# A change to a kernel

A Trainium2 kernel in raw Bass. Each change is traced through the code before it is run; then its result is given, and at the end why.

## The inputs

From the reference program:

~~~python
kernel_name = 'mk_gnn_resnorm_d1_gnn_r64_e00aa3'
~~~

The reference program's inputs, by name, type and shape:

~~~text
x: float32 [20000, 512]
src: int32 [5000]
dst: int32 [5000]
L0_gnn_Wl0: float32 [512, 512]
L0_gnn_bl0: float32 [512]
L0_gnn_Wr0: float32 [512, 512]
L0_gnn_g0: float32 [512]
L0_gnn_b0: float32 [512]
L0_gnn_Wl1: float32 [512, 512]
L0_gnn_bl1: float32 [512]
L0_gnn_Wr1: float32 [512, 512]
L0_gnn_g1: float32 [512]
L0_gnn_b1: float32 [512]
L0_gnn_Wl2: float32 [512, 512]
L0_gnn_bl2: float32 [512]
L0_gnn_Wr2: float32 [512, 512]
L0_gnn_g2: float32 [512]
L0_gnn_b2: float32 [512]
L0_gnn_a_prelu: float32 [1]
~~~

## The kernel

This version passes the check below. Parts that the changes do not touch are left out, as marked.

~~~python
from contextlib import ExitStack
import numpy as np
import concourse.bass as bass
from concourse import mybir
P = 128
ALU = mybir.AluOpType
ACT = mybir.ActivationFunctionType
F32 = mybir.dt.float32
F32R = mybir.dt.float32r
I32 = mybir.dt.int32
I16 = mybir.dt.int16
L = 3
TG = 4
UG = L * TG
EPS = 1e-5
FAR = 65536.0
def reach(eng, sem, count):
    if isinstance(count, int) and count <= 0:
        return
    eng.wait_ge(sem, count)
def build_program(nc, x, src, dst, Wl, bl, Wr, g, b, a_prelu, ident_in, edge_no_in, row_select_in,
                  dst_pad_in, src_pad_in, out):
    N, D = x.shape
    E = src.shape[0]
    KC = D // P
    GROUP = TG * P
    NG = N // GROUP
    REST = N - NG * GROUP
    ET = -(-E // P)
    EP = ET * P
    AB = 4
    assert N < 2 ** 15 and D == 512 and NG % 2 == 1 and NG >= 5 and 0 < REST <= P and ET % AB == 0 and ET >= 2 * AB
    NU = UG * NG
    UNITS = NU + L
    h_dram = [nc.dram_tensor(f"h{l + 1}_scratch", [N, D], F32).ap() for l in range(L - 1)]
    dst_dram = nc.dram_tensor("dst_padded", [EP + 2], I32).ap()
    src_dram = nc.dram_tensor("src_padded", [EP], I32).ap()
    with ExitStack() as ctx:
        def sb(name, shape, dt=F32):
            return ctx.enter_context(nc.sbuf_tensor(name, shape, dt))
        def sem(name):
            return ctx.enter_context(nc.semaphore(name))
        w_hi = [sb(f"w_hi{i}", [P, KC, D], F32R) for i in range(2 * L)]
        w_lo = [sb(f"w_lo{i}", [P, KC, D], F32R) for i in range(2 * L)]
        bias2 = sb("bias2", [2, L, D], F32R)
        ones2 = sb("ones2", [2, P], F32R)
        gain = sb("gain", [P, L, D])
# ... lines 48 to 55 left out
        hT_hi = [sb(f"hT_hi{i}", [P, KC, P], F32R) for i in range(2)]
        hT_lo = [sb(f"hT_lo{i}", [P, KC, P], F32R) for i in range(2)]
        y = [sb(f"y{i}", [P, D]) for i in range(2)]
        neg = [sb(f"neg{i}", [P, D]) for i in range(2)]
        stats = [sb(f"stats{i}", [P, 6]) for i in range(2)]
        mv = [sb(f"mv{i}", [P, 2]) for i in range(2)]
# ... lines 62 to 69 left out
        rows_of = sb("rows_of", [P, ET, 3], I32)
        rcount = sb("rcount", [P, ET])
        dst_col = sb("dst_col", [P, ET])
        gather_rows = [sb(f"gather_rows{i}", [P, 2], I32) for i in range(AB)]
        scatter_rows = [sb(f"scatter_rows{i}", [P, 1], I32) for i in range(AB)]
        dense_only = ExitStack()
        rest_x, rest_h1, rest_h2, rest_out = [
            dense_only.enter_context(nc.sbuf_tensor(f"rest_{name}", [P, D], F32)) for name in ("x", "h1", "h2", "out")]
        ps = [ctx.enter_context(nc.psum_tensor(f"ps{i}", [P, D], F32)) for i in range(8)]
        ps_t, ps_z, ps_a, ps_s = ps[0:2], ps[2:4], ps[4:6], ps[6:8]
        passed = {e: sem(f"passed_{e}") for e in ("dve", "pool")}
        stage = [o_sb[0], o_sb[1], h_sb[0], h_sb[1]]
        WORDER = [("r", l) for l in range(L)] + [("l", l) for l in range(L)]
        DIAGONAL = [("r", l) for l in range(1, L)]
        x_in = [sem(f"x_in{i}") for i in range(2)]
        def group_view(dram, first_row):
            return dram[bass.ds(first_row, GROUP), :].rearrange("(p j) d -> p j d", j=TG)
        with ExitStack() as sctx:
            def ssb(name, shape, dt=F32):
                return sctx.enter_context(nc.sbuf_tensor(name, shape, dt))
            def ssem(name):
                return sctx.enter_context(nc.semaphore(name))
# ... lines 92 to 123 left out
            with nc.Block() as block:
                @block.sync
                def _(sp):
                    def load_weight(i):
                        side, l = WORDER[i]
                        w = (Wr if side == "r" else Wl)[l]
                        if i >= 4:
                            sp.wait_ge(w_turned, KC * (i - 3))
                        sp.dma_start(stage[i % 4][:], w.rearrange("(c p) k -> p c k", p=P)).then_inc(w_in[i % 4], 16)
                    sp.dma_start(ident[:], ident_in).then_inc(ident_in_sem, 16)
# ... lines 134 to 155 left out
                    sp.dma_start(slope[:], a_prelu.rearrange("(a c) -> a c", a=1).to_broadcast([P, 1])).then_inc(slope_in, 16)
                    sp.dma_start(x_sb[0][:], group_view(x, 0)).then_inc(x_in[0], 16)
                    for l in range(L):
                        sp.dma_start(gain[:, l, :], g[l].rearrange("(a d) -> a d", a=1).to_broadcast([P, D])).then_inc(affine_in, 16)
                        sp.dma_start(shift[:, l, :], b[l].rearrange("(a d) -> a d", a=1).to_broadcast([P, D])).then_inc(affine_in, 16)
                    sp.wait_ge(affine_in, 2 * 16 * L)
                @block.tensor
                def _(pe):
                    def turn_weight(i):
                        pe.wait_ge(w_in[i % 4], 16 * (i // 4 + 1))
                        if WORDER[i] in DIAGONAL:
                            pe.wait_ge(w_diag, DIAGONAL.index(WORDER[i]) + 1)
                        for k in range(KC):
                            n = KC * i + k
                            if n >= len(w_banks):
                                pe.wait_ge(w_low, n - len(w_banks) + 1)
                            for c in range(KC):
                                mm = pe.transpose(w_banks[n % len(w_banks)][:, c * P:(c + 1) * P],
                                                  stage[i % 4][:, c, k * P:(k + 1) * P], ident[:])
                            mm.then_inc(w_turned, 1)
# ... lines 176 to 189 left out
                @block.scalar
                def _(act):
                    for i in range(2 * L):
                        if i == 4:
                            act.wait_ge(const_in, 16 * (1 + L))
                            for l in range(L):
                                nc.scalar.copy(bias2[:, l, :], bias_raw[l]).then_inc(bias_high, 1)
                        for k in range(KC):
                            n = KC * i + k
                            act.wait_ge(w_turned, n + 1)
                            nc.scalar.copy(w_hi[i][:, k, :], w_banks[n % len(w_banks)][:]).then_inc(w_high, 1)
                @block.gpsimd
                def _(pool):
# ... lines 203 to 216 left out
                    def split_low(i):
                        for k in range(KC):
                            n = KC * i + k
                            dve.wait_ge(w_high, n + 1)
                            nc.vector.tensor_tensor(w_lo[i][:, k, :], w_banks[n % len(w_banks)][:],
                                                    w_hi[i][:, k, :].bitcast(F32), ALU.subtract).then_inc(w_low, 1)
                    step = [0]
                    def then(ins):
                        step[0] += 1
                        ins.then_inc(prep, 1)
                        dve.wait_ge(prep, step[0])
# ... lines 228 to 274 left out
        z_ready = sem("z_ready")
        stat_done = sem("stat_done")
        mv_done = sem("mv_done")
        gained = sem("gained")
        veps_done = sem("veps_done")
        rstd_done = sem("rstd_done")
        scaled = sem("scaled")
        shifted = sem("shifted")
        parted = sem("parted")
        h_done = sem("h_done")
        summed = sem("summed")
        ostat_done = sem("ostat_done")
        omv_done = sem("omv_done")
        oveps_done = sem("oveps_done")
        orstd_done = sem("orstd_done")
        omean_done = sem("omean_done")
# ... lines 291 to 294 left out
        LAST_UNITS = L * (TG + 1)
        class Unit:
            def __init__(self, half, par, k):
                while k < 0:
                    half, par, k = (half, 0, k + UG) if par else (half - 1, 1, k + UG)
                while k >= UG and not self.is_last(half, par):
                    half, par, k = (half + 1, 0, k - UG) if par else (half, 1, k - UG)
                self.half, self.par, self.k = half, par, k
                self.tiles = TG + 1 if self.is_last(half, par) else TG
                self.l, self.j = k // self.tiles, k % self.tiles
                self.group = 2 * half + par
                self.base = 2 * UG * half + UG * par
                self.no = self.base + k
                self.ring = k % 2
            @staticmethod
            def is_last(half, par):
                return isinstance(half, int) and 2 * half + par == NG - 1
            def exists(self):
                return not isinstance(self.no, int) or 0 <= self.no < UNITS
            def source(self):
                if self.j == TG:
                    return rest_x[:] if self.l == 0 else rest_h[self.l - 1][:]
                return x_sb[self.par][:, self.j, :] if self.l == 0 else h_sb[self.l - 1][:, self.j, :]
            def target(self):
                if self.j == TG:
                    return rest_h[self.l][:] if self.l < L - 1 else rest_out[:]
                return h_sb[self.l][:, self.j, :] if self.l < L - 1 else o_sb[self.par][:, self.j, :]
        class Output:
            def __init__(self, half, par, j):
                self.j, self.ring = j, j % 2
                self.no = 2 * TG * half + TG * par + j
                last = Unit.is_last(half, par)
                self.units = 2 * UG * half + UG * par + (L - 1) * (TG + last) + j + 1
                self.o = rest_out[:] if j == TG else o_sb[par][:, j, :]
                self.x = rest_x[:] if j == TG else x_sb[par][:, j, :]
        def slots(half, par):
            return LAST_UNITS + 5 if Unit.is_last(half, par) else UG
        def output_steps(half, par, k, sum0=None, sum1=None, whole_sum=None, stats_=None, root=None, norm=None):
            prev = Unit(half, par, -UG)
            if whole_sum and Unit.is_last(half, par):
# ... lines 335 to 337 left out
            for step, back in ((norm, 3), (root, 2), (stats_, 2), (sum1, 1), (sum0, 0)):
# ... lines 339 to 346 left out
                elif back > 1:
                    j = k - back - (L - 1) * (TG + 1) - 1
                    if 0 <= j <= TG:
                        step(Output(half, par, j))
        def all_groups(eng, group):
            group(0, 0)
            with eng.Fori(0, (NG - 3) // 2) as i:
                group(i, 1)
                group(i + 1, 0)
            group((NG - 3) // 2, 1)
            group((NG - 1) // 2, 0)
        def sync_dense(sp):
            def load_x(half, par, group):
                sp.dma_start(x_sb[par][:], group_view(x, GROUP * group)).then_inc(x_in[par], 16)
            def group(half, par):
                u = Unit(half, par, 0)
                sp.wait_ge(h_done, u.no + TG)
                sp.dma_start(group_view(h_dram[0], GROUP * u.group), h_sb[0][:]).then_inc(h_stored[0], 16)
                if not (isinstance(half, int) and u.group == 0):
                    prev = Unit(half, par, -UG)
                    sp.wait_ge(summed, TG * u.group)
                    if not (isinstance(half, int) and u.group == NG - 1):
                        load_x(prev.half, prev.par, u.group + 1)
                    sp.wait_ge(o_done, TG * u.group)
                    sp.dma_start(group_view(out, GROUP * prev.group), o_sb[prev.par][:]).then_inc(o_stored[prev.par], 16)
                sp.wait_ge(h_done, u.no + u.tiles + TG)
                sp.dma_start(group_view(h_dram[1], GROUP * u.group), h_sb[1][:]).then_inc(h_stored[1], 16)
            load_x(0, 1, 1)
            sp.dma_start(rest_x[0:REST], x[NG * GROUP:N, :]).then_inc(rest_in, 16)
            all_groups(sp, group)
            for l in range(L - 1):
                sp.wait_ge(h_done, NU - UG + (TG + 1) * (l + 1))
                sp.dma_start(h_dram[l][NG * GROUP:N, :], rest_h[l][0:REST]).then_inc(h_stored[l], 16)
            sp.wait_ge(o_done, TG * NG)
            sp.dma_start(group_view(out, GROUP * (NG - 1)), o_sb[(NG - 1) % 2][:]).then_inc(o_stored[(NG - 1) % 2], 16)
            sp.wait_ge(o_done, TG * NG + 1)
            sp.dma_start(out[NG * GROUP:N, :], rest_out[0:REST]).then_inc(o_stored[NG % 2], 16)
            for l in range(L - 1):
                sp.wait_ge(h_stored[l], 16 * (NG + 1))
            sp.wait_ge(o_stored[0], 16 * (-(-NG // 2)))
            sp.wait_ge(o_stored[1], 16 * (NG // 2 + 1))
        def mm3(pe, acc, aT_hi, aT_lo, w, start, stop, chunks=range(KC)):
            for k in chunks:
                for a, ww in ((aT_hi, w_hi[w]), (aT_hi, w_lo[w]), (aT_lo, w_hi[w])):
                    mm = pe.matmul(acc[:], a[:, k, :], ww[:, k, :], start=start, stop=stop and k == KC - 1 and a is aT_lo)
                    start = False
            return mm
        def tensor_dense(pe):
            def turn(u):
                if u.j == TG and u.l == 0:
                    pe.wait_ge(rest_in, 16)
                elif u.l == 0:
                    pe.wait_ge(x_in[u.par], 16 * (u.half + 1))
                else:
                    pe.wait_ge(h_done, u.no - u.tiles + 1)
                reach(pe, low, u.no - 1)
                for k in range(KC):
                    mm = pe.transpose(ps_t[u.ring][:, k * P:(k + 1) * P], u.source()[:, k * P:(k + 1) * P], ident[:])
                mm.then_inc(turned, 1)
            def begin_product(u):
                reach(pe, gained, u.no - 1)
                pe.matmul(ps_z[u.ring][:], ones2[:], bias2[:, u.l, :], start=True, stop=False)
                pe.wait_ge(low, u.no + 1)
                mm3(pe, ps_z[u.ring], hT_hi[u.ring], hT_lo[u.ring], u.l, False, True, range(1))
            def end_product(u):
                mm3(pe, ps_z[u.ring], hT_hi[u.ring], hT_lo[u.ring], u.l, False, True, range(1, KC)).then_inc(z_ready, 1)
            def group(half, par):
                for k in range(slots(half, par)):
                    for stage_, ahead in ((begin_product, 0), (turn, 1), (end_product, 0)):
                        u = Unit(half, par, k + ahead)
                        if u.exists():
                            stage_(u)
            turn(Unit(0, 0, 0))
            all_groups(pe, group)
        def scalar_dense(act):
            def take_high(u):
                act.wait_ge(turned, u.no + 1)
                reach(act, z_ready, u.no - 1)
                nc.scalar.copy(flat(hT_hi[u.ring]), ps_t[u.ring][:]).then_inc(high, 1)
            def scale(u):
                act.wait_ge(gained, u.no + 1)
                act.wait_ge(rstd_done, u.no + 1)
                nc.scalar.activation(y[u.ring][:], y[u.ring][:], ACT.Identity, scale=rstd[u.ring][:, 0:1]).then_inc(scaled, 1)
            def part(u):
                act.wait_ge(shifted, u.no + 1)
                reach(act, h_done, u.no - 1)
                nc.scalar.activation(neg[u.ring][:], y[u.ring][:], ACT.Relu, scale=-1.0).then_inc(parted, 1)
            def out_norm(t):
                act.wait_ge(orstd_done, t.no + 1)
                act.wait_ge(omean_done, t.no + 1)
                nc.scalar.activation(t.o, t.o, ACT.Identity, scale=orstd[t.ring][:, 0:1],
                                     bias=omean[t.ring][:, 0:1]).then_inc(o_done, 1)
            def group(half, par):
                for k in range(slots(half, par)):
                    for stage_, ahead in ((take_high, 1), (part, -2), (scale, -1)):
                        u = Unit(half, par, k + ahead)
                        if u.exists():
                            stage_(u)
                    output_steps(half, par, k, norm=out_norm)
            take_high(Unit(0, 0, 0))
            all_groups(act, group)
        def gpsimd_dense(pool):
            def rsqrt(u):
                pool.wait_ge(mv_done, u.no + 1)
                reach(pool, scaled, u.no - 1)
                pool.sem_inc(passed["pool"], 1)
                nc.gpsimd.tensor_scalar(veps[u.ring][:], mv[u.ring][:, 1:2], EPS, None, ALU.add).then_inc(veps_done, 1)
                pool.wait_ge(veps_done, u.no + 1)
                nc.gpsimd.tensor_tensor(rstd[u.ring][:], veps[u.ring][:], minus_half[:], ALU.pow).then_inc(rstd_done, 1)
            def add_shift(u):
                pool.wait_ge(scaled, u.no + 1)
                nc.gpsimd.tensor_tensor(y[u.ring][:], y[u.ring][:], shift[:, u.l, :], ALU.add).then_inc(shifted, 1)
            def out_sum_left(t):
                pool.wait_ge(h_done, t.units)
                nc.gpsimd.tensor_tensor(t.o[:, 0:D // 2], t.o[:, 0:D // 2], t.x[:, 0:D // 2], ALU.add)
            def out_sum_right(t):
                nc.gpsimd.tensor_tensor(t.o[:, D // 2:D], t.o[:, D // 2:D], t.x[:, D // 2:D], ALU.add).then_inc(summed, 1)
            def out_rsqrt(t):
                pool.wait_ge(omv_done, t.no + 1)
                if isinstance(t.no, int):
                    reach(pool, o_done, t.no - 1)
                pool.sem_inc(passed["pool"], 1)
                nc.gpsimd.tensor_scalar(oveps[t.ring][:], omv[t.ring][:, 1:2], EPS, None, ALU.add).then_inc(oveps_done, 1)
                pool.wait_ge(oveps_done, t.no + 1)
                nc.gpsimd.tensor_tensor(orstd[t.ring][:], oveps[t.ring][:], minus_half[:], ALU.pow).then_inc(orstd_done, 1)
                pool.wait_ge(orstd_done, t.no + 1)
                pool.sem_inc(passed["pool"], 1)
                nc.gpsimd.tensor_scalar(omean[t.ring][:], omv[t.ring][:, 0:1], orstd[t.ring][:, 0:1], -1.0,
                                        ALU.mult, ALU.mult).then_inc(omean_done, 1)
            def group(half, par):
                for k in range(slots(half, par)):
                    u = Unit(half, par, k - 1)
                    if u.exists():
                        rsqrt(u)
                    output_steps(half, par, k, sum0=out_sum_left, sum1=out_sum_right, root=out_rsqrt)
                    if u.exists():
                        add_shift(u)
            all_groups(pool, group)
        def vector_dense(dve):
            def take_low(u):
                dve.wait_ge(high, u.no + 1)
                reach(dve, z_ready, u.no - 1)
                nc.vector.tensor_tensor(flat(hT_lo[u.ring]), ps_t[u.ring][:],
                                        flat(hT_hi[u.ring]).bitcast(F32),
                                        ALU.subtract).then_inc(low, 1)
            def statistics(u):
                dve.wait_ge(z_ready, u.no + 1)
                nc.vector.bn_stats(stats[u.ring][:], ps_z[u.ring][:]).then_inc(stat_done, 1)
            def mean(u):
                dve.wait_ge(stat_done, u.no + 1)
                reach(dve, parted, u.no - 1)
                dve.sem_inc(passed["dve"], 1)
                nc.vector.bn_aggr(mv[u.ring][:], stats[u.ring][:]).then_inc(mv_done, 1)
            def normal(u):
                dve.wait_ge(mv_done, u.no + 1)
                nc.vector.scalar_tensor_tensor(y[u.ring][:], ps_z[u.ring][:], mv[u.ring][:, 0:1], gain[:, u.l, :],
                                               ALU.subtract, ALU.mult).then_inc(gained, 1)
            def prelu(u):
                dve.wait_ge(parted, u.no + 1)
                if u.j == TG:
                    pass
                elif u.l < L - 1:
                    reach(dve, turned, u.base + (TG * (u.l + 1) + u.j + 1 - UG))
                    reach(dve, h_stored[u.l], 16 * u.group)
                else:
                    reach(dve, o_stored[u.par], 16 * u.half)
                nc.vector.scalar_tensor_tensor(u.target(), neg[u.ring][:], slope_less[:, 0:1], y[u.ring][:],
                                               ALU.mult, ALU.add).then_inc(h_done, 1)
            def out_sum(t):
                dve.wait_ge(h_done, t.units)
                nc.vector.tensor_tensor(t.o, t.o, t.x, ALU.add).then_inc(summed, 1)
            def out_statistics(t):
                dve.wait_ge(summed, t.no + 1)
                nc.vector.bn_stats(ostats[t.ring][:], t.o).then_inc(ostat_done, 1)
            def out_mean(t):
                dve.wait_ge(ostat_done, t.no + 1)
                dve.sem_inc(passed["dve"], 1)
                nc.vector.bn_aggr(omv[t.ring][:], ostats[t.ring][:]).then_inc(omv_done, 1)
            def group(half, par):
                for k in range(slots(half, par)):
                    u = Unit(half, par, k - 1)
                    if u.exists():
                        statistics(u)
                    output_steps(half, par, k, stats_=out_statistics)
                    if u.exists():
                        mean(u)
                    output_steps(half, par, k, stats_=out_mean)
                    if u.exists():
                        normal(u)
                    for stage_, ahead in ((take_low, 1), (prelu, -2)):
                        u = Unit(half, par, k + ahead)
                        if u.exists():
                            stage_(u)
                    output_steps(half, par, k, whole_sum=out_sum)
# ... lines 541 to 557 left out
        z_sb = [o_sb[1][:, 2 + i, :] for i in range(2)]
        carried = [x_sb[1][:, i, 0:P] for i in range(2)]
        over = [x_sb[1][:, 2 + i, :] for i in range(2)]
        NB = ET // AB
# ... lines 562 to 567 left out
        e_turned = sem("e_turned")
        e_summed = sem("e_summed")
        e_z_ready = sem("e_z_ready")
        e_a_ready = sem("e_a_ready")
        e_high = sem("e_high")
        e_shigh = sem("e_shigh")
        e_mean = sem("e_mean")
        e_scaled = sem("e_scaled")
        e_parted = sem("e_parted")
        e_z_sum = sem("e_z_sum")
        e_low = sem("e_low")
# ... lines 579 to 596 left out
        class Edges:
            def __init__(self, l, body, k):
                body, k = body + k // AB, k % AB
                self.l, self.body = l, body
                self.t = AB * body + k
                self.no = ET * l + self.t
                self.r4, self.r2 = k, k % 2
                self.use = NB * l + body
            def exists(self):
                return not isinstance(self.t, int) or 0 <= self.t < ET
        def all_tiles(eng, slot):
            for l in range(L):
                for k in range(-4, 2 * AB):
                    slot(l, 0, k)
                if NB > 3:
                    with eng.Fori(2, NB - 1) as body:
                        for k in range(AB):
                            slot(l, body, k)
                if NB > 2:
                    for k in range(AB):
                        slot(l, NB - 1, k)
                for k in range(6):
                    slot(l, NB, k)
        def steps(l, body, k, *todo):
            for step_, ahead in todo:
                v = Edges(l, body, k + ahead)
                if v.exists():
                    step_(v)
        def h_in(l):
            return x if l == 0 else h_dram[l - 1]
        def gpsimd_edges(pool):
            def gather(v):
                reach(pool, m_landed[v.r4], 16 * v.use)
                reach(pool, self_landed[v.r4], 16 * v.use)
                if v.l == L - 1:
                    reach(pool, xe_landed[v.r4], 16 * v.body)
                pool.sem_inc(passed["pool"], 1)
                nc.gpsimd.tensor_copy(gather_rows[v.r4][:], tile_rows(v, 0, 2)).then_inc(e_rows, 1)
                pool.wait_ge(e_rows, v.no + 1)
                if isinstance(v.t, int) and v.t == 0 and v.l > 0:
                    for i in range(AB):
                        pool.wait_ge(scattered[i], 16 * NB * v.l)
                reach(pool, e_summed, v.no - AB + 1)
                pool.sem_inc(passed["pool"], 1)
                pool.indirect_dma_start(m_in[v.r4], None, h_in(v.l),
                                        bass.IndirectOffsetOnAxis(gather_rows[v.r4][:, 0:1], 0)).then_inc(m_landed[v.r4], 16)
                reach(pool, e_turned, v.no - AB + 1)
                pool.sem_inc(passed["pool"], 1)
                pool.indirect_dma_start(self_in[v.r4], None, h_in(v.l),
                                        bass.IndirectOffsetOnAxis(gather_rows[v.r4][:, 1:2], 0)).then_inc(self_landed[v.r4], 16)
            def gather_x(v):
                if v.l < L - 1:
                    return
                reach(pool, e_osum, v.no - ET * (L - 1) - AB + 1)
                pool.sem_inc(passed["pool"], 1)
                pool.indirect_dma_start(xe_in[v.r4], None, x,
                                        bass.IndirectOffsetOnAxis(gather_rows[v.r4][:, 1:2], 0)).then_inc(xe_landed[v.r4], 16)
            def rsqrt(v):
                pool.wait_ge(e_mv, v.no + 1)
                reach(pool, e_shifted, v.no - 1)
                pool.sem_inc(passed["pool"], 1)
                nc.gpsimd.tensor_scalar(veps[v.r2][:], mv[v.r2][:, 1:2], EPS, None, ALU.add).then_inc(e_veps, 1)
                pool.wait_ge(e_veps, v.no + 1)
                nc.gpsimd.tensor_tensor(rstd[v.r2][:], veps[v.r2][:], minus_half[:], ALU.pow).then_inc(e_rstd, 1)
            def add_shift(v):
                if v.l == L - 1:
                    return
                pool.wait_ge(e_scaled, v.no + 1)
                nc.gpsimd.tensor_tensor(y[v.r2][:], y[v.r2][:], shift[:, v.l, :], ALU.add).then_inc(e_shifted, 1)
            def out_rsqrt(v):
                if v.l < L - 1:
                    return
                n = v.no - ET * (L - 1)
                reach(pool, e_o, n - 1)
                pool.wait_ge(e_oveps, n + 1)
                nc.gpsimd.tensor_tensor(orstd[v.r2][:], oveps[v.r2][:], minus_half[:], ALU.pow).then_inc(e_orstd, 1)
            def scatter(v, ready, count):
                reach(pool, scattered[v.r4], 16 * v.use)
                pool.sem_inc(passed["pool"], 1)
                nc.gpsimd.tensor_copy(scatter_rows[v.r4][:], tile_rows(v, 2, 3)).then_inc(e_srows, 1)
                pool.wait_ge(e_srows, v.no + 1)
                pool.wait_ge(ready, count)
                pool.sem_inc(passed["pool"], 1)
                pool.indirect_dma_start(out if v.l == L - 1 else h_dram[v.l],
                                        bass.IndirectOffsetOnAxis(scatter_rows[v.r4][:, 0:1], 0), res[v.r4], None,
                                        bounds_check=N - 1, oob_is_err=False).then_inc(scattered[v.r4], 16)
            def scatter_h(v):
                if v.l < L - 1:
                    scatter(v, e_h, v.no + 1)
            def scatter_out(v):
                if v.l == L - 1:
                    scatter(v, e_o, v.no - ET * (L - 1) + 1)
            def slot(l, body, k):
                steps(l, body, k, (gather, 4), (gather_x, 1), (rsqrt, -1), (scatter_h, -3), (out_rsqrt, -3), (add_shift, -1),
                      (scatter_out, -5))
            all_tiles(pool, slot)
            for i in range(AB):
                pool.wait_ge(scattered[i], 16 * NB * L)
        def tile_rows(v, c0, c1):
            return rows_of[:, bass.ds(v.t, 1), c0:c1].rearrange("p a c -> p (a c)")
        def tensor_edges(pe):
            def turn(v):
                pe.wait_ge(self_landed[v.r4], 16 * (v.use + 1))
                reach(pe, e_low, v.no - 1)
                for k in range(KC):
                    mm = pe.transpose(ps_t[v.r2][:, k * P:(k + 1) * P], self_in[v.r4][:, k * P:(k + 1) * P], ident[:])
                mm.then_inc(e_turned, 1)
            def sum_messages(v):
                pe.wait_ge(e_same, v.no + 1)
                pe.wait_ge(m_landed[v.r4], 16 * (v.use + 1))
                reach(pe, e_carry, v.no - 1)
                for k in range(KC):
                    mm = pe.matmul(ps_s[v.r2][:, k * P:(k + 1) * P], m_in[v.r4][:, k * P:(k + 1) * P], same[v.r2][:],
                                   start=True, stop=True)
                mm.then_inc(e_summed, 1)
            def product_self(v):
                reach(pe, e_z_sum, v.no - 1)
                pe.matmul(ps_z[v.r2][:], ones2[:], bias2[:, v.l, :], start=True, stop=False)
                pe.wait_ge(e_low, v.no + 1)
                mm3(pe, ps_z[v.r2], hT_hi[v.r2], hT_lo[v.r2], v.l, False, True).then_inc(e_z_ready, 1)
            def product_mean(v):
                pe.wait_ge(e_slow, v.no + 1)
                mm3(pe, ps_a[v.r2], sT_hi[v.r2], sT_lo[v.r2], L + v.l, True, True).then_inc(e_a_ready, 1)
            def slot(l, body, k):
                steps(l, body, k, (product_self, 0), (turn, 1), (sum_messages, 2), (product_mean, 0))
            all_tiles(pe, slot)
        def scalar_edges(act):
            def mean(v):
                act.wait_ge(e_a_ready, v.no + 1)
                reach(act, e_gained, v.no - 1)
                nc.scalar.activation(z_sb[v.r2], ps_a[v.r2][:], ACT.Identity,
                                     scale=rcount[:, bass.ds(v.t, 1)]).then_inc(e_mean, 1)
            def take_high(v):
                act.wait_ge(e_turned, v.no + 1)
                reach(act, e_z_ready, v.no - 1)
                nc.scalar.copy(flat(hT_hi[v.r2]), ps_t[v.r2][:]).then_inc(e_high, 1)
            def take_sum_high(v):
                act.wait_ge(e_carry, v.no + 1)
                reach(act, e_a_ready, v.no - 1)
                nc.scalar.copy(flat(sT_hi[v.r2]), sumT[v.r2]).then_inc(e_shigh, 1)
            def part(v):
                act.wait_ge(e_shifted, v.no + 1)
                reach(act, e_h, v.no - 1)
                nc.scalar.activation(neg[v.r2][:], y[v.r2][:], ACT.Relu, scale=-1.0).then_inc(e_parted, 1)
            def scale(v):
                if v.l == L - 1:
                    return
                act.wait_ge(e_gained, v.no + 1)
                act.wait_ge(e_rstd, v.no + 1)
                nc.scalar.activation(y[v.r2][:], y[v.r2][:], ACT.Identity, scale=rstd[v.r2][:, 0:1]).then_inc(e_scaled, 1)
            def take_over(v):
                if isinstance(v.t, int) and v.t == 0:
                    return
                act.wait_ge(e_same, v.no + 1)
                act.wait_ge(e_carry, v.no)
                for k in range(KC):
                    ins = nc.scalar.activation(over[v.r2][:, k * P:(k + 1) * P], carried[v.r2], ACT.Identity,
                                               scale=sumT[1 - v.r2][:, (k + 1) * P - 1:(k + 1) * P])
                ins.then_inc(e_taken_over, 1)
            def out_norm(v):
                if v.l < L - 1:
                    return
                act.wait_ge(e_orstd, v.no - ET * (L - 1) + 1)
                act.wait_ge(e_omean, v.no - ET * (L - 1) + 1)
                nc.scalar.activation(res[v.r4], res[v.r4], ACT.Identity, scale=orstd[v.r2][:, 0:1],
                                     bias=omean[v.r2][:, 0:1]).then_inc(e_o, 1)
            def slot(l, body, k):
                steps(l, body, k, (mean, -1), (take_sum_high, 1), (take_over, 2), (part, -2),
                      (take_high, 1), (scale, -1), (out_norm, -4))
            all_tiles(act, slot)
        def vector_edges(dve):
            def add_products(v):
                dve.wait_ge(e_mean, v.no + 1)
                nc.vector.tensor_tensor(z_sb[v.r2], z_sb[v.r2], ps_z[v.r2][:], ALU.add).then_inc(e_z_sum, 1)
            def take_low(v):
                dve.wait_ge(e_high, v.no + 1)
                nc.vector.tensor_tensor(flat(hT_lo[v.r2]), ps_t[v.r2][:], flat(hT_hi[v.r2]).bitcast(F32),
                                        ALU.subtract).then_inc(e_low, 1)
            def carry(v):
                dve.wait_ge(e_summed, v.no + 1)
                reach(dve, e_slow, v.no - 1)
                if isinstance(v.t, int) and v.t == 0:
                    nc.vector.tensor_copy(sumT[v.r2], ps_s[v.r2][:]).then_inc(e_carry, 1)
                    return
                dve.wait_ge(e_taken_over, v.no - v.l)
                nc.vector.tensor_tensor(sumT[v.r2], over[v.r2], ps_s[v.r2][:], ALU.add).then_inc(e_carry, 1)
            def take_sum_low(v):
                dve.wait_ge(e_shigh, v.no + 1)
                nc.vector.tensor_tensor(flat(sT_lo[v.r2]), sumT[v.r2], flat(sT_hi[v.r2]).bitcast(F32),
                                        ALU.subtract).then_inc(e_slow, 1)
            def statistics(v):
                dve.wait_ge(e_z_sum, v.no + 1)
                nc.vector.bn_stats(stats[v.r2][:], z_sb[v.r2]).then_inc(e_stat, 1)
            def mean(v):
                dve.wait_ge(e_stat, v.no + 1)
                reach(dve, e_parted, v.no - 1)
                dve.sem_inc(passed["dve"], 1)
                nc.vector.bn_aggr(mv[v.r2][:], stats[v.r2][:]).then_inc(e_mv, 1)
            def normal(v):
                dve.wait_ge(e_mv, v.no + 1)
                nc.vector.scalar_tensor_tensor(y[v.r2][:], z_sb[v.r2], mv[v.r2][:, 0:1], gain[:, v.l, :],
                                               ALU.subtract, ALU.mult).then_inc(e_gained, 1)
            def scale_and_shift(v):
                if v.l < L - 1:
                    return
                dve.wait_ge(e_gained, v.no + 1)
                dve.wait_ge(e_rstd, v.no + 1)
                nc.vector.scalar_tensor_tensor(y[v.r2][:], y[v.r2][:], rstd[v.r2][:, 0:1], shift[:, v.l, :],
                                               ALU.mult, ALU.add).then_inc(e_shifted, 1)
            def compare(v):
                reach(dve, e_summed, v.no - 1)
                reach(dve, e_carry, v.no - 1)
                here = dst_row[:, bass.ds(v.t * P + 1, P)]
                if not (isinstance(v.t, int) and v.t == 0):
                    nc.vector.tensor_scalar(carried[v.r2], here, dst_row[:, bass.ds(v.t * P, 1)], None, ALU.is_equal)
                nc.vector.tensor_scalar(same[v.r2][:], here, dst_col[:, bass.ds(v.t, 1)], None,
                                        ALU.is_equal).then_inc(e_same, 1)
            def prelu(v):
                dve.wait_ge(e_parted, v.no + 1)
                reach(dve, scattered[v.r4], 16 * v.use)
                nc.vector.scalar_tensor_tensor(res[v.r4], neg[v.r2][:], slope_less[:, 0:1], y[v.r2][:],
                                               ALU.mult, ALU.add).then_inc(e_h, 1)
            def out_sum(v):
                if v.l < L - 1:
                    return
                n = v.no - ET * (L - 1)
                dve.wait_ge(xe_landed[v.r4], 16 * (v.body + 1))
                dve.wait_ge(e_h, v.no + 1)
                nc.vector.tensor_tensor(res[v.r4], res[v.r4], xe_in[v.r4], ALU.add).then_inc(e_osum, 1)
            def out_statistics(v):
                if v.l < L - 1:
                    return
                n = v.no - ET * (L - 1)
                dve.wait_ge(e_osum, n + 1)
                nc.vector.bn_stats(ostats[v.r2][:], res[v.r4]).then_inc(e_ostat, 1)
            def out_mean(v):
                if v.l < L - 1:
                    return
                dve.wait_ge(e_ostat, v.no - ET * (L - 1) + 1)
                dve.sem_inc(passed["dve"], 1)
                nc.vector.bn_aggr(omv[v.r2][:], ostats[v.r2][:]).then_inc(e_omv, 1)
            def out_variance(v):
                if v.l < L - 1:
                    return
                dve.wait_ge(e_omv, v.no - ET * (L - 1) + 1)
                nc.vector.tensor_scalar(oveps[v.r2][:], omv[v.r2][:, 1:2], EPS, None, ALU.add).then_inc(e_oveps, 1)
            def out_shift(v):
                if v.l < L - 1:
                    return
                n = v.no - ET * (L - 1)
                dve.wait_ge(e_orstd, n + 1)
                reach(dve, e_o, n - 1)
                nc.vector.scalar_tensor_tensor(omean[v.r2][:], omv[v.r2][:, 0:1], -1.0, orstd[v.r2][:],
                                               ALU.mult, ALU.mult).then_inc(e_omean, 1)
            def slot(l, body, k):
                steps(l, body, k, (carry, 1), (add_products, -1), (out_statistics, -3), (statistics, -1), (out_mean, -3),
                      (out_variance, -3), (mean, -1), (compare, 3), (normal, -1),
                      (take_sum_low, 1), (scale_and_shift, -1), (prelu, -2), (take_low, 1), (out_shift, -3), (out_sum, -2))
# ... lines 855 to 860 left out
def flat(t):
    return t[:].rearrange("p k n -> p (k n)")
def kernel(**inputs):
# ... lines 864 to 867 left out
    def given(name, array):
        array = np.ascontiguousarray(array)
        arrays[f"in_{name}"] = array
        return nc.dram_tensor(f"in_{name}", array.shape, mybir.dt.from_np(array.dtype), kind="ExternalInput").ap()
    N = inputs["x"].shape[0]
    E = inputs["src"].shape[0]
    ET = -(-E // P)
# ... lines 875 to 881 left out
    out = nc.dram_tensor("out", x.shape, F32, kind="ExternalOutput").ap()
# ... lines 883 to 888 left out
~~~

## The check

Each version is built for the chip and then run in the instruction-level simulator with its race detector on. The run must end, and the outputs must be finite and agree with the reference within bounds. A version can fail by a data race, a semaphore race, a deadlock, NaN or inf, wrong values, a read of memory that it has not written, or a refusal by the build. The simulator fills memory that was never written with NaN and refuses most reads of bytes that still belong to an earlier tile.

## Change 1, to the kernel above

~~~diff
--- before.py
+++ after.py
@@ -33,6 +33,7 @@
     NU = UG * NG
     UNITS = NU + L
     h_dram = [nc.dram_tensor(f"h{l + 1}_scratch", [N, D], F32).ap() for l in range(L - 1)]
+    z_dram = nc.dram_tensor("z1_scratch", [N, D], F32).ap()
     dst_dram = nc.dram_tensor("dst_padded", [EP + 2], I32).ap()
     src_dram = nc.dram_tensor("src_padded", [EP], I32).ap()
     with ExitStack() as ctx:
@@ -73,10 +74,13 @@
         gather_rows = [sb(f"gather_rows{i}", [P, 2], I32) for i in range(AB)]
         scatter_rows = [sb(f"scatter_rows{i}", [P, 1], I32) for i in range(AB)]
         dense_only = ExitStack()
+        z_out = dense_only.enter_context(nc.sbuf_tensor("z_out", [P, TG, D], F32))
         rest_x, rest_h1, rest_h2, rest_out = [
             dense_only.enter_context(nc.sbuf_tensor(f"rest_{name}", [P, D], F32)) for name in ("x", "h1", "h2", "out")]
         ps = [ctx.enter_context(nc.psum_tensor(f"ps{i}", [P, D], F32)) for i in range(8)]
         ps_t, ps_z, ps_a, ps_s = ps[0:2], ps[2:4], ps[4:6], ps[6:8]
+        ZB = 4
+        z_banks = ps[2:2 + ZB]
         passed = {e: sem(f"passed_{e}") for e in ("dve", "pool")}
         stage = [o_sb[0], o_sb[1], h_sb[0], h_sb[1]]
         WORDER = [("r", l) for l in range(L)] + [("l", l) for l in range(L)]
@@ -281,6 +285,8 @@
         scaled = sem("scaled")
         shifted = sem("shifted")
         parted = sem("parted")
+        z_copied = sem("z_copied")
+        z_stored = sem("z_stored")
         h_done = sem("h_done")
         summed = sem("summed")
         ostat_done = sem("ostat_done")
@@ -306,6 +312,8 @@
                 self.base = 2 * UG * half + UG * par
                 self.no = self.base + k
                 self.ring = k % 2
+                self.bank = k % ZB
+                self.firsts = 2 * TG * half + TG * par + self.j + 1
             @staticmethod
             def is_last(half, par):
                 return isinstance(half, int) and 2 * half + par == NG - 1
@@ -360,6 +368,8 @@
                 sp.dma_start(x_sb[par][:], group_view(x, GROUP * group)).then_inc(x_in[par], 16)
             def group(half, par):
                 u = Unit(half, par, 0)
+                sp.wait_ge(z_copied, Unit(half, par, TG - 1).firsts)
+                sp.dma_start(group_view(z_dram, GROUP * u.group), z_out[:]).then_inc(z_stored, 16)
                 sp.wait_ge(h_done, u.no + TG)
                 sp.dma_start(group_view(h_dram[0], GROUP * u.group), h_sb[0][:]).then_inc(h_stored[0], 16)
                 if not (isinstance(half, int) and u.group == 0):
@@ -374,6 +384,8 @@
             load_x(0, 1, 1)
             sp.dma_start(rest_x[0:REST], x[NG * GROUP:N, :]).then_inc(rest_in, 16)
             all_groups(sp, group)
+            sp.wait_ge(z_copied, TG * NG + 1)
+            sp.dma_start(z_dram[NG * GROUP:N, :], rest_out[0:REST]).then_inc(z_stored, 16)
             for l in range(L - 1):
                 sp.wait_ge(h_done, NU - UG + (TG + 1) * (l + 1))
                 sp.dma_start(h_dram[l][NG * GROUP:N, :], rest_h[l][0:REST]).then_inc(h_stored[l], 16)
@@ -381,6 +393,7 @@
             sp.dma_start(group_view(out, GROUP * (NG - 1)), o_sb[(NG - 1) % 2][:]).then_inc(o_stored[(NG - 1) % 2], 16)
             sp.wait_ge(o_done, TG * NG + 1)
             sp.dma_start(out[NG * GROUP:N, :], rest_out[0:REST]).then_inc(o_stored[NG % 2], 16)
+            sp.wait_ge(z_stored, 16 * (NG + 1))
             for l in range(L - 1):
                 sp.wait_ge(h_stored[l], 16 * (NG + 1))
             sp.wait_ge(o_stored[0], 16 * (-(-NG // 2)))
@@ -404,12 +417,15 @@
                     mm = pe.transpose(ps_t[u.ring][:, k * P:(k + 1) * P], u.source()[:, k * P:(k + 1) * P], ident[:])
                 mm.then_inc(turned, 1)
             def begin_product(u):
-                reach(pe, gained, u.no - 1)
-                pe.matmul(ps_z[u.ring][:], ones2[:], bias2[:, u.l, :], start=True, stop=False)
+                before = Unit(u.half, u.par, u.k - ZB)
+                reach(pe, gained, u.no - ZB + 1)
+                if before.exists() and before.l == 0:
+                    pe.wait_ge(z_copied, before.firsts)
+                pe.matmul(z_banks[u.bank][:], ones2[:], bias2[:, u.l, :], start=True, stop=False)
                 pe.wait_ge(low, u.no + 1)
-                mm3(pe, ps_z[u.ring], hT_hi[u.ring], hT_lo[u.ring], u.l, False, True, range(1))
+                mm3(pe, z_banks[u.bank], hT_hi[u.ring], hT_lo[u.ring], u.l, False, True, range(1))
             def end_product(u):
-                mm3(pe, ps_z[u.ring], hT_hi[u.ring], hT_lo[u.ring], u.l, False, True, range(1, KC)).then_inc(z_ready, 1)
+                mm3(pe, z_banks[u.bank], hT_hi[u.ring], hT_lo[u.ring], u.l, False, True, range(1, KC)).then_inc(z_ready, 1)
             def group(half, par):
                 for k in range(slots(half, par)):
                     for stage_, ahead in ((begin_product, 0), (turn, 1), (end_product, 0)):
@@ -427,6 +443,13 @@
                 act.wait_ge(gained, u.no + 1)
                 act.wait_ge(rstd_done, u.no + 1)
                 nc.scalar.activation(y[u.ring][:], y[u.ring][:], ACT.Identity, scale=rstd[u.ring][:, 0:1]).then_inc(scaled, 1)
+            def copy_first_product(u):
+                if u.l > 0:
+                    return
+                act.wait_ge(gained, u.no + 1)
+                if u.j < TG:
+                    reach(act, z_stored, 16 * u.group)
+                nc.scalar.copy(z_out[:, u.j, :] if u.j < TG else rest_out[:], z_banks[u.bank][:]).then_inc(z_copied, 1)
             def part(u):
                 act.wait_ge(shifted, u.no + 1)
                 reach(act, h_done, u.no - 1)
@@ -438,7 +461,7 @@
                                      bias=omean[t.ring][:, 0:1]).then_inc(o_done, 1)
             def group(half, par):
                 for k in range(slots(half, par)):
-                    for stage_, ahead in ((take_high, 1), (part, -2), (scale, -1)):
+                    for stage_, ahead in ((take_high, 1), (part, -2), (scale, -1), (copy_first_product, -1)):
                         u = Unit(half, par, k + ahead)
                         if u.exists():
                             stage_(u)
@@ -491,7 +514,7 @@
                                         ALU.subtract).then_inc(low, 1)
             def statistics(u):
                 dve.wait_ge(z_ready, u.no + 1)
-                nc.vector.bn_stats(stats[u.ring][:], ps_z[u.ring][:]).then_inc(stat_done, 1)
+                nc.vector.bn_stats(stats[u.ring][:], z_banks[u.bank][:]).then_inc(stat_done, 1)
             def mean(u):
                 dve.wait_ge(stat_done, u.no + 1)
                 reach(dve, parted, u.no - 1)
@@ -499,12 +522,13 @@
                 nc.vector.bn_aggr(mv[u.ring][:], stats[u.ring][:]).then_inc(mv_done, 1)
             def normal(u):
                 dve.wait_ge(mv_done, u.no + 1)
-                nc.vector.scalar_tensor_tensor(y[u.ring][:], ps_z[u.ring][:], mv[u.ring][:, 0:1], gain[:, u.l, :],
+                nc.vector.scalar_tensor_tensor(y[u.ring][:], z_banks[u.bank][:], mv[u.ring][:, 0:1], gain[:, u.l, :],
                                                ALU.subtract, ALU.mult).then_inc(gained, 1)
             def prelu(u):
                 dve.wait_ge(parted, u.no + 1)
                 if u.j == TG:
-                    pass
+                    if u.l == L - 1:
+                        dve.wait_ge(z_stored, 16 * (NG + 1))
                 elif u.l < L - 1:
                     reach(dve, turned, u.base + (TG * (u.l + 1) + u.j + 1 - UG))
                     reach(dve, h_stored[u.l], 16 * u.group)
@@ -602,6 +626,7 @@
                 self.no = ET * l + self.t
                 self.r4, self.r2 = k, k % 2
                 self.use = NB * l + body
+                self.turns = self.no - ET
             def exists(self):
                 return not isinstance(self.t, int) or 0 <= self.t < ET
         def all_tiles(eng, slot):
@@ -622,6 +647,8 @@
                 v = Edges(l, body, k + ahead)
                 if v.exists():
                     step_(v)
+        STORED_PRODUCT = (0,)
+        VECTOR_SHIFTS = (0, L - 1)
         def h_in(l):
             return x if l == 0 else h_dram[l - 1]
         def gpsimd_edges(pool):
@@ -640,9 +667,13 @@
                 pool.sem_inc(passed["pool"], 1)
                 pool.indirect_dma_start(m_in[v.r4], None, h_in(v.l),
                                         bass.IndirectOffsetOnAxis(gather_rows[v.r4][:, 0:1], 0)).then_inc(m_landed[v.r4], 16)
-                reach(pool, e_turned, v.no - AB + 1)
+            def gather_self(v):
+                if v.l == 0 or (v.l == 1 and isinstance(v.t, int) and v.t < AB):
+                    reach(pool, e_z_sum, v.no - AB + 1)
+                else:
+                    reach(pool, e_turned, v.turns - AB + 1)
                 pool.sem_inc(passed["pool"], 1)
-                pool.indirect_dma_start(self_in[v.r4], None, h_in(v.l),
+                pool.indirect_dma_start(self_in[v.r4], None, z_dram if v.l in STORED_PRODUCT else h_in(v.l),
                                         bass.IndirectOffsetOnAxis(gather_rows[v.r4][:, 1:2], 0)).then_inc(self_landed[v.r4], 16)
             def gather_x(v):
                 if v.l < L - 1:
@@ -659,7 +690,7 @@
                 pool.wait_ge(e_veps, v.no + 1)
                 nc.gpsimd.tensor_tensor(rstd[v.r2][:], veps[v.r2][:], minus_half[:], ALU.pow).then_inc(e_rstd, 1)
             def add_shift(v):
-                if v.l == L - 1:
+                if v.l in VECTOR_SHIFTS:
                     return
                 pool.wait_ge(e_scaled, v.no + 1)
                 nc.gpsimd.tensor_tensor(y[v.r2][:], y[v.r2][:], shift[:, v.l, :], ALU.add).then_inc(e_shifted, 1)
@@ -687,7 +718,7 @@
                 if v.l == L - 1:
                     scatter(v, e_o, v.no - ET * (L - 1) + 1)
             def slot(l, body, k):
-                steps(l, body, k, (gather, 4), (gather_x, 1), (rsqrt, -1), (scatter_h, -3), (out_rsqrt, -3), (add_shift, -1),
+                steps(l, body, k, (gather, 4), (gather_self, 2), (gather_x, 1), (rsqrt, -1), (scatter_h, -3), (out_rsqrt, -3), (add_shift, -1),
                       (scatter_out, -5))
             all_tiles(pool, slot)
             for i in range(AB):
@@ -696,8 +727,10 @@
             return rows_of[:, bass.ds(v.t, 1), c0:c1].rearrange("p a c -> p (a c)")
         def tensor_edges(pe):
             def turn(v):
+                if v.l in STORED_PRODUCT:
+                    return
                 pe.wait_ge(self_landed[v.r4], 16 * (v.use + 1))
-                reach(pe, e_low, v.no - 1)
+                reach(pe, e_low, v.turns - 1)
                 for k in range(KC):
                     mm = pe.transpose(ps_t[v.r2][:, k * P:(k + 1) * P], self_in[v.r4][:, k * P:(k + 1) * P], ident[:])
                 mm.then_inc(e_turned, 1)
@@ -711,8 +744,10 @@
                 mm.then_inc(e_summed, 1)
             def product_self(v):
                 reach(pe, e_z_sum, v.no - 1)
+                if v.l in STORED_PRODUCT:
+                    return
                 pe.matmul(ps_z[v.r2][:], ones2[:], bias2[:, v.l, :], start=True, stop=False)
-                pe.wait_ge(e_low, v.no + 1)
+                pe.wait_ge(e_low, v.turns + 1)
                 mm3(pe, ps_z[v.r2], hT_hi[v.r2], hT_lo[v.r2], v.l, False, True).then_inc(e_z_ready, 1)
             def product_mean(v):
                 pe.wait_ge(e_slow, v.no + 1)
@@ -727,8 +762,10 @@
                 nc.scalar.activation(z_sb[v.r2], ps_a[v.r2][:], ACT.Identity,
                                      scale=rcount[:, bass.ds(v.t, 1)]).then_inc(e_mean, 1)
             def take_high(v):
-                act.wait_ge(e_turned, v.no + 1)
-                reach(act, e_z_ready, v.no - 1)
+                if v.l in STORED_PRODUCT:
+                    return
+                act.wait_ge(e_turned, v.turns + 1)
+                reach(act, e_z_ready, v.turns - 1)
                 nc.scalar.copy(flat(hT_hi[v.r2]), ps_t[v.r2][:]).then_inc(e_high, 1)
             def take_sum_high(v):
                 act.wait_ge(e_carry, v.no + 1)
@@ -739,7 +776,7 @@
                 reach(act, e_h, v.no - 1)
                 nc.scalar.activation(neg[v.r2][:], y[v.r2][:], ACT.Relu, scale=-1.0).then_inc(e_parted, 1)
             def scale(v):
-                if v.l == L - 1:
+                if v.l in VECTOR_SHIFTS:
                     return
                 act.wait_ge(e_gained, v.no + 1)
                 act.wait_ge(e_rstd, v.no + 1)
@@ -767,9 +804,14 @@
         def vector_edges(dve):
             def add_products(v):
                 dve.wait_ge(e_mean, v.no + 1)
-                nc.vector.tensor_tensor(z_sb[v.r2], z_sb[v.r2], ps_z[v.r2][:], ALU.add).then_inc(e_z_sum, 1)
+                if v.l in STORED_PRODUCT:
+                    dve.wait_ge(self_landed[v.r4], 16 * (v.use + 1))
+                with_self = self_in[v.r4] if v.l in STORED_PRODUCT else ps_z[v.r2][:]
+                nc.vector.tensor_tensor(z_sb[v.r2], z_sb[v.r2], with_self, ALU.add).then_inc(e_z_sum, 1)
             def take_low(v):
-                dve.wait_ge(e_high, v.no + 1)
+                if v.l in STORED_PRODUCT:
+                    return
+                dve.wait_ge(e_high, v.turns + 1)
                 nc.vector.tensor_tensor(flat(hT_lo[v.r2]), ps_t[v.r2][:], flat(hT_hi[v.r2]).bitcast(F32),
                                         ALU.subtract).then_inc(e_low, 1)
             def carry(v):
@@ -797,7 +839,7 @@
                 nc.vector.scalar_tensor_tensor(y[v.r2][:], z_sb[v.r2], mv[v.r2][:, 0:1], gain[:, v.l, :],
                                                ALU.subtract, ALU.mult).then_inc(e_gained, 1)
             def scale_and_shift(v):
-                if v.l < L - 1:
+                if v.l not in VECTOR_SHIFTS:
                     return
                 dve.wait_ge(e_gained, v.no + 1)
                 dve.wait_ge(e_rstd, v.no + 1)
~~~

### Trace

1. The hunks, in the diff's order.
- `z_dram`: new DRAM tensor [N, D].
- `z_out`: new SBUF tensor, 8192 bytes per partition. `z_banks = ps[2:6]`, `ZB = 4`.
- Semaphores `z_copied` and `z_stored`. `Unit.bank = k % 4` and `Unit.firsts`.
- `sync_dense`: stores of `z_out` per group and of `rest_out` once, with a final wait.
- `begin_product`: waits `gained` at `u.no - 3` and `z_copied`. It, `end_product`, `statistics` and `normal` use `z_banks`.
- Scalar: `copy_first_product` at ahead -1.
- Dense `prelu`: the last rest unit waits `z_stored`.
- Edges: `turns = no - ET`, `STORED_PRODUCT = (0,)`, `VECTOR_SHIFTS = (0, 2)`.
- `gather_self` is split off at ahead 2 and reads `z_dram` for layer 0.
- `add_shift`, `scale` and `scale_and_shift` switch on `VECTOR_SHIFTS`.
- `turn`, `product_self`, `take_high` and `take_low` skip layer 0 and count by `turns`. `add_products` reads `self_in` in layer 0.

2. Space and allocation. The visible large buffers include 96 KiB of weights, and `z_out` adds 8 KiB while `dense_only` is open. Several buffers are in omitted lines, so the total cannot be formed. No refusal can be derived.

3. Do four banks rotate correctly over a group edge? UG is 12, a multiple of 4, so `k % ZB` equals `no % 4`. Unit 0 uses ps2, unit 1 ps3, unit 2 ps4, unit 3 ps5, unit 4 ps2. For unit 4, `reach(pe, gained, u.no - ZB + 1)` gives 1, so unit 0's `normal` has read the bank. `before` is unit 0 with l = 0 and `firsts` 1, so the scalar copy is waited for too. In the last group, k = 8 gives before k = 4, j = 4, `firsts = 4*(NG-1)+5`, which is the fifth copy. At k = 0 of a later group, `before` is k = 8 of the previous one, l = 2, with no copy. Bank reuse is closed by these two waits.

4. Can ACT and DVE meet in one bank? `copy_first_product` has `act.wait_ge(gained, u.no + 1)`, after both DVE reads of unit u. DVE next reads the bank of u+1, and PE cannot return to this bank before `z_copied`. The Trainium skill's PSUM page names bank × quadrant as the unit of collision; here the banks differ.

5. Does the relaxed `gained` wait expose other rings? hT_hi is rewritten after `reach(act, z_ready, u.no - 1)`. hT_lo waits on `high` and `z_ready`. `mv` and y are guarded by `reach(dve, parted, u.no - 1)`. None relied on PE's older `gained` count.

6. `z_out` reuse: group 0 copies four times, and sp waits `z_copied` 4, then stores. Group 1's j = 0 waits `z_stored` 16. Middle group g waits 16·g, which is one full completion per earlier store, and each store is issued only after copies that waited for the previous one. The final sum of 16·(NG+1) includes the rest. `rest_out` is copied at l = 0 and overwritten by the last `prelu`, which waits 16·(NG+1). Does that deadlock? sp reaches the rest store after `h_done` for unit 8 of the last group and `o_done` for the previous group's outputs. All of that work precedes unit 14's `prelu`. The omitted `output_steps` lines decide the exact slots of the sums; nothing printed contradicts this.

7. Who writes `z_dram` before the edge gather? The group stores and the rest store cover rows 0 to N-1, and sp waits for `z_stored` at its end. The product uses `w_hi[u.l]` with `bias2[:, u.l]`, the same as edge `product_self` in layer 0. Offsets come from column 1 of `gather_rows`, as before.

8. `gather_self` at ahead 2: tile t+2's row list was written two slots earlier and `e_rows` was waited for. The list's next overwrite waits `self_landed` 16·use. In layer 0 `self_in` reuse waits `e_z_sum` at no-3, after `add_products` of the tile four back. In layer 1, tiles 0–3 use the same count. Tile 4 waits `e_turned` at turns-3 = 1, which is layer 1 tile 0. These counts match the skipped turns.

9. PE edges: `ps_a` reuse was covered by `reach(pe, e_z_sum, v.no - 1)`, which still stands before the layer 0 return. In layer 1 `turn` of tile 0 has turns = 0; `take_high` waits `e_turned` 1 and `take_low` waits `e_high` 1. `product_self` waits `e_low` 1. The renumbering of `e_turned`, `e_high`, `e_low` and `e_z_ready` is consistent.

10. Is `e_scaled` renumbered in the same way? Its only printed increment is in `scale`, which now begins `if v.l in VECTOR_SHIFTS: return`. Layer 0 therefore adds nothing. In layer 0 `add_shift` also returns, and `scale_and_shift` increments `e_shifted`, so layer 0 runs on: `rsqrt` waits `e_shifted` at no-1 and `part` at no+1, both met by DVE.

11. Layer 1, tile 0: `v.no = ET`. `scale` on ACT runs and `e_scaled` becomes 1. `add_shift` on Pool runs `pool.wait_ge(e_scaled, v.no + 1)`, which is ET+1. ET is at least 8, so it asks for at least 9. Could later `scale` calls supply the rest? Layer 1 has ET tiles, and layer 2 is in `VECTOR_SHIFTS`, so the lifetime maximum is ET, below ET+1 even with no stall. Before the change layer 0 supplied ET increments, which made the count right.

12. What stalls: Pool holds at `add_shift` of layer 1 tile 0. `e_shifted` stays at ET, so ACT's `part` waits ET+1, `e_parted` stops, and DVE's `prelu` stops. Pool's following gathers and scatters never issue. No other printed increment feeds `e_scaled`; the omitted edge lines beside its users are few and are not guessed at.

13. Weighing: the dense additions and the other edge counts close on their printed waits. The `e_scaled` wait cannot be met on any schedule, since its threshold exceeds every increment there will be. The forecast is a hang in the edge phase at layer 1's first tile, with no earlier fault found.

Verdict before the run: it deadlocks (chance of passing: 3 in 100).

### Result

The version deadlocked.

~~~text
DeadlockException: Deadlock detected!
simulate(): machine quiescent with 30 timeline(s) still parked — deadlock:
  core 0 I-10240: parked on SemWait { wait: SyncWait { sync_type: semaphore, id: 177, ant_name: Some("e_parted"), wait_mode: sem_ge_imm, wait_value: Some(41), wait_reg: None }, receive_overhead_ns: 11 }
  core 0 I-11496: parked on SemWait { wait: SyncWait { sync_type: semaphore, id: 97, ant_name: Some("barrier_Pool_Activation_PE_DVE_SP_release"), wait_mode: sem_ge_imm, wait_value: Some(1), wait_reg: None }, receive_overhead_ns: 0 }
  core 0 I-5405: parked on SemWait { wait: SyncWait { sync_type: semaphore, id: 176, ant_name: Some("e_scaled"), wait_mode: sem_ge_imm, wait_value: Some(41), wait_reg: None }, receive_overhead_ns: 35 }
  core 0 I-7261: parked on SemWait { wait: SyncWait { sync_type: semaphore, id: 179, ant_name: Some("e_low"), wait_mode: sem_ge_imm, wait_value: Some(4), wait_reg: None }, receive_overhead_ns: 29 }
[cut]
~~~

## Trying a fix

Steps 10 to 12 found it. With ET = 40, the parked `e_scaled` wait for 41 is `add_shift` of layer 1, tile 0, against at most 40 increments. The `e_parted` 41 is `prelu` of that tile. The `e_low` 4 fits `product_self` of tile 3, whose `take_low` follows that `prelu`. The message is cut.

~~~diff
--- before.py
+++ after.py
@@ -693,5 +693,5 @@
                 if v.l in VECTOR_SHIFTS:
                     return
-                pool.wait_ge(e_scaled, v.no + 1)
+                pool.wait_ge(e_scaled, v.turns + 1)
                 nc.gpsimd.tensor_tensor(y[v.r2][:], y[v.r2][:], shift[:, v.l, :], ALU.add).then_inc(e_shifted, 1)
             def out_rsqrt(v):
~~~

`add_shift` now runs only in layer 1 and waits for 1 to ET, exactly what `scale` supplies there, tile by tile. Every y row is still scaled before Pool adds the shift. No printed wait but this one names `e_scaled`, and no space is added. The remaining risk is a race or wrong value in layers 1 and 2, which the hang hid. Their renumbered counts close on the printed lines, so that risk looks small. Chance of passing: 90 in 100.

The patched version passed the check.

The pass confirms that the `e_scaled` count was the only fault the check had left to find. The patch cures it: Pool again waits for the `scale` of its own tile, with no order added and no part of the change given up. No race or wrong value showed in layers 1 and 2, the forecast's open risk. The patched version was not run on a chip.

## Why change 1 failed

The rule comes from the code: a threshold must not exceed the total of increments its semaphore will ever get. In the passing kernel `scale` ran in layers 0 and 1 and skipped only the last, so `v.no + 1` counted every increment up to the tile's own. By the code's arithmetic a chip would hang as well (not run).

The trace in hindsight. Steps 10 to 12 decided it, and the first run bore them out. Step 2 left the space total open; the build succeeded, which settles it.

Step 6 rested in part on left-out `output_steps` lines for the order before unit 14's `prelu`. The patched version keeps those lines and passes, so in the simulator no deadlock lies there. The same pass supports steps 3 to 5 and 7 to 9 in the simulator. The trace named no second fault, and none showed.

To carry over. When a stage is made to skip a layer, list each semaphore whose increments it drops and recount every wait on each, on all engines, comparing each threshold after the skip with all the increments that can have arrived without that wait being passed, those from before the skip included.
